# A change to a kernel

A Trainium2 kernel in Tile for eight cores. Each change is traced through the code before it is run; then its result is given, and at the end why.

## The inputs

From the reference program:

~~~python
kernel_name = 'mk_decoder_postln_d1_seqx_r8_e7f242'
~~~

The reference program's inputs, by name, type and shape, before any split over the cores:

~~~text
x: bfloat16 [32, 128, 128]
ctx_1024: bfloat16 [32, 77, 128]
L0_attn_Wq: bfloat16 [128, 128]
L0_attn_bq: bfloat16 [128]
L0_attn_Wk: bfloat16 [128, 128]
L0_attn_bk: bfloat16 [128]
L0_attn_Wv: bfloat16 [128, 128]
L0_attn_bv: bfloat16 [128]
L0_attn_Wo: bfloat16 [128, 128]
L0_attn_bo: bfloat16 [128]
L0_xattn_W_Q: bfloat16 [16, 128, 64]
L0_xattn_W_K: bfloat16 [16, 128, 64]
L0_xattn_W_V: bfloat16 [16, 128, 64]
L0_xattn_W_O: bfloat16 [1024, 128]
L0_ffn_Wr: bfloat16 [128, 8]
L0_ffn_W1: bfloat16 [8, 128, 512]
L0_ffn_b1: bfloat16 [8, 512]
L0_ffn_W2: bfloat16 [8, 512, 128]
L0_ffn_b2: bfloat16 [8, 128]
~~~

## The kernel

This version passes the check below.

~~~python
import concourse.tile as tile
import concourse.bass as bass
from concourse import mybir
from concourse.libnrt import PhysicalAddress, get_dma_mask_from_physical, logical_to_physical_core_id
AF = mybir.ActivationFunctionType
OP = mybir.AluOpType
AX = mybir.AxisListType
F32 = mybir.dt.float32
BF = mybir.dt.bfloat16
F16 = mybir.dt.float16
EPS = 1e-5
ALL8 = ("core_a", "core_b", "hbm")
GROUPS = [list(range(8))]
NB, T, D, S, H, SP = 4, 128, 128, 77, 16, 80
E, DI, NC_ = 8, 512, 10
CAP = 1024
ITERS = 6
def input_shard_spec():
    return {"x": (ALL8, None, None), "ctx_1024": (ALL8, None, None)}
def kernel(tc, ins, outs):
    nc = tc.nc
    out = outs[0]
    V, A, P, T_ = nc.vector, nc.scalar, nc.gpsimd, nc.tensor
    with tc.sbuf_pool(name="sb", bufs=1) as sb, tc.sbuf_pool(name="wk", bufs=2) as wk, \
            tc.psum_pool(name="pbig", bufs=2) as pbig, tc.psum_pool(name="psml", bufs=4) as psml:
        def big(name):
            return pbig.tile([128, 1024], F32, name=name, tag="big")
        def small(name, dt=F32):
            return psml.tile([128, 512 if dt == F32 else 1024], dt, name=name, tag="small")
        x = sb.tile([128, NB, D], BF, name="x")
        nc.sync.dma_start(out=x[:], in_=ins["x"].rearrange("b p f -> p b f"))
        wq = sb.tile([128, 128], BF, name="wq")
        A.dma_start(out=wq[:], in_=ins["L0_attn_Wq"][:, :])
        wkk = sb.tile([128, 128], BF, name="wkk")
        A.dma_start(out=wkk[:], in_=ins["L0_attn_Wk"][:, :])
        bq = sb.tile([128, 1], BF, name="bq")
        nc.sync.dma_start(out=bq[:], in_=ins["L0_attn_bq"][:].unsqueeze(1))
        wo = sb.tile([128, 128], BF, name="wo")
        A.dma_start(out=wo[:], in_=ins["L0_attn_Wo"][:, :])
        wv = sb.tile([128, 128], BF, name="wv")
        nc.sync.dma_start(out=wv[:], in_=ins["L0_attn_Wv"][:, :])
        WK = sb.tile([128, 16, 64], BF, name="WK")
        A.dma_start(out=WK[:], in_=ins["L0_xattn_W_K"].rearrange("h (b i) k -> (h b) i k", i=16))
        WQ = sb.tile([128, 16, 64], BF, name="WQ")
        nc.sync.dma_start(out=WQ[:], in_=ins["L0_xattn_W_Q"].rearrange("h (b i) k -> (h b) i k", i=16))
        ctx = sb.tile([S, NB, D], BF, name="ctx")
        nc.sync.dma_start(out=ctx[:], in_=ins["ctx_1024"].rearrange("b s f -> s b f"))
        bv = sb.tile([128, 1], BF, name="bv")
        nc.sync.dma_start(out=bv[:], in_=ins["L0_attn_bv"][:].unsqueeze(1))
        bo = sb.tile([1, 128], BF, name="bo")
        A.dma_start(out=bo[:], in_=ins["L0_attn_bo"][:].unsqueeze(0))
        WV = sb.tile([128, 16, 64], BF, name="WV")
        A.dma_start(out=WV[:], in_=ins["L0_xattn_W_V"].rearrange("h (b i) k -> (h b) i k", i=16))
        WO = sb.tile([128, 8, 128], BF, name="WO")
        for h2 in range(2):
            nc.sync.dma_start(out=WO[h2 * 64:(h2 + 1) * 64, :, :],
                              in_=ins["L0_xattn_W_O"].rearrange("(g h v) o -> g v h o", g=2, v=64)[h2])
        W1 = sb.tile([128, E, DI], BF, name="W1")
        A.dma_start(out=W1[1:128, :, :], in_=ins["L0_ffn_W1"].rearrange("e p f -> p e f")[1:128, :, :])
        nc.sync.dma_start(out=W1[0:1, :, :], in_=ins["L0_ffn_b1"][:, :].unsqueeze(0))
        W1r = sb.tile([128, E, DI], BF, name="W1r")
        nc.sync.dma_start(out=W1r[1:128, :, :],
                          in_=ins["L0_ffn_W1"].rearrange("e p f -> p e f")[0:1, :, :].to_broadcast([127, E, DI]))
        W2 = sb.tile([128, E, 4, D], BF, name="W2")
        A.dma_start(out=W2[:], in_=ins["L0_ffn_W2"].rearrange("e (p c) f -> p e c f", c=4))
        Wr = sb.tile([128, E], BF, name="Wr")
        nc.sync.dma_start(out=Wr[:], in_=ins["L0_ffn_Wr"][:, :])
        b2 = sb.tile([E, D], BF, name="b2")
        nc.sync.dma_start(out=b2[:], in_=ins["L0_ffn_b2"][:, :])
        A.preload_act_table_set("natural_log_exp_and_others")
        ident = sb.tile([128, 128], BF, name="ident")
        P.memset(ident[:], 1.0)
        P.affine_select(out=ident[:], in_=ident[:], pattern=[[-1, 128]], compare_op=OP.is_equal, fill=0.0, base=0, channel_multiplier=1)
        cpad = sb.tile([128, NB, 336], BF, name="cpad")
        V.memset(cpad[:], 0.0)
        ones1 = sb.tile([1, 128], BF, name="ones1")
        P.memset(ones1[:], 1.0)
        epst = sb.tile([128, 1], F32, name="epst")
        P.memset(epst[:], EPS)
        G = sb.tile([128, NB, H, SP], BF, name="G")
        P.memset(G[:, :, :, S:SP], 0.0)
        Ind = sb.tile([128, 5, 8], BF, name="Ind")
        P.memset(Ind[:], 1.0)
        P.affine_select(out=Ind[:], in_=Ind[:], pattern=[[128, 5], [-SP, 8]], compare_op=OP.is_ge, fill=0.0, base=0, channel_multiplier=1)
        P.affine_select(out=Ind[:], in_=Ind[:], pattern=[[-128, 5], [SP, 8]], compare_op=OP.is_ge, fill=0.0, base=S - 1, channel_multiplier=-1)
        IndT = sb.tile([8, 640], BF, name="IndT")
        P.memset(IndT[:], 1.0)
        P.affine_select(out=IndT[:], in_=IndT[:], pattern=[[1, 640]], compare_op=OP.is_ge, fill=0.0, base=0, channel_multiplier=-SP)
        P.affine_select(out=IndT[:], in_=IndT[:], pattern=[[-1, 640]], compare_op=OP.is_ge, fill=0.0, base=S - 1, channel_multiplier=SP)
        identf = sb.tile([128, 128], F32, name="identf")
        P.tensor_copy(identf[:], ident[:])
        mask16 = sb.tile([128, 16], F16, name="mask16")
        m16v = sb.tile([128, 8, 16], F16, name="m16v")
        P.memset(m16v[:], 1.0)
        P.affine_select(out=m16v[:], in_=m16v[:], pattern=[[-16, 8], [-1, 16]], compare_op=OP.is_equal, fill=0.0, base=0, channel_multiplier=1)
        i16 = sb.tile([128, 16], F32, name="i16")
        for i in range(16):
            P.memset(i16[:, i:i + 1], float(i + 1))
        ip1 = sb.tile([128, 1], F32, name="ip1")
        junk16 = sb.tile([128, 16], F32, name="junk16")
        P.memset(W1r[0:1, :, :], 0.0)
        V.tensor_reduce(mask16[:], m16v[:].rearrange("p j i -> p i j"), axis=AX.X, op=OP.max)
        V.tensor_tensor(junk16[:], i16[:], mask16[:], op=OP.mult)
        V.tensor_reduce(ip1[:], junk16[:], axis=AX.X, op=OP.add)
        scl = sb.tile([128, 1], F32, name="scl")
        P.memset(scl[:], 1.0)
        P.memset(scl[0:1, :], 0.0)
        sbi = sb.tile([128, 1], F32, name="sbi")
        P.memset(sbi[:], 0.0)
        P.memset(sbi[0:1, :], 1.0)
        pxT = small("pxT", BF)
        for b in range(NB):
            T_.transpose(pxT[:, b * 128:(b + 1) * 128], x[:, b, :], ident[:])
        xT = sb.tile([128, NB, 128], BF, name="xT")
        V.tensor_copy(xT[:].rearrange("p b t -> p (b t)"), pxT[:, :512])
        pM = small("pM")
        T_.matmul(pM[:, 0:128], lhsT=wq[:], rhs=wkk[:], start=True, stop=True)
        T_.matmul(pM[:, 128:129], lhsT=wkk[:], rhs=bq[:], start=True, stop=True)
        M = sb.tile([128, 128], BF, name="M")
        A.activation(M[:], pM[:, 0:128], AF.Copy, scale=0.125)
        cb = sb.tile([128, 1], F32, name="cb")
        A.activation(cb[:], pM[:, 128:129], AF.Copy, scale=0.125)
        pY = small("pY")
        T_.matmul(pY[:], lhsT=M[:], rhs=xT[:].rearrange("p b t -> p (b t)"), start=True, stop=True)
        YT = sb.tile([128, NB, 128], BF, name="YT")
        V.tensor_scalar(YT[:].rearrange("p b t -> p (b t)"), pY[:], cb[:], None, op0=OP.add)
        pS = small("pS")
        for b in range(NB):
            T_.matmul(pS[:, b * 128:(b + 1) * 128], lhsT=YT[:, b, :], rhs=xT[:, b, :], start=True, stop=True)
        pwoT = small("pwoT", BF)
        T_.transpose(pwoT[:, 0:128], wo[:], ident[:])
        woT = sb.tile([128, 128], BF, name="woT")
        A.copy(woT[:], pwoT[:, 0:128])
        pWv = small("pWv")
        T_.matmul(pWv[:, 0:128], lhsT=wv[:], rhs=woT[:], start=True, stop=True)
        bvb = sb.tile([128, 128], BF, name="bvb")
        V.tensor_copy(bvb[:], bv[:].to_broadcast([128, 128]))
        T_.matmul(pWv[:, 128:256], lhsT=bvb[:], rhs=woT[:], start=True, stop=False)
        T_.matmul(pWv[:, 128:256], lhsT=ones1[:], rhs=bo[:], start=False, stop=True)
        Wp = sb.tile([128, 128], BF, name="Wp")
        A.copy(Wp[:], pWv[:, 0:128])
        xres = sb.tile([128, NB, 128], F32, name="xres")
        V.tensor_tensor(xres[:], x[:], pWv[:, 128:256].unsqueeze(1).to_broadcast([128, NB, 128]), op=OP.add)
        pV = small("pV")
        for b in range(NB):
            T_.matmul(pV[:, b * 128:(b + 1) * 128], lhsT=xT[:, b, :], rhs=Wp[:], start=True, stop=True)
        Vp = sb.tile([128, NB, 128], BF, name="Vp")
        A.copy(Vp[:].rearrange("p b t -> p (b t)"), pV[:])
        nm = sb.tile([128, NB], F32, name="nm")
        V.tensor_reduce(nm[:], pS[:].rearrange("p (b k) -> p b k", b=NB), axis=AX.X, op=OP.max, negate=True)
        Pb = sb.tile([128, NB, 128], BF, name="Pb")
        sm = sb.tile([128, NB], F32, name="sm")
        for b in range(NB):
            A.activation(Pb[:, b, :], pS[:, b * 128:(b + 1) * 128], AF.Exp, bias=nm[:, b:b + 1], accum_out=sm[:, b:b + 1])
        rs = sb.tile([128, NB], F32, name="rs")
        V.reciprocal(rs[:], sm[:])
        pPT = small("pPT", BF)
        for b in range(NB):
            T_.transpose(pPT[:, b * 128:(b + 1) * 128], Pb[:, b, :], ident[:])
        PT = sb.tile([128, NB, 128], BF, name="PT")
        V.tensor_copy(PT[:].rearrange("p b t -> p (b t)"), pPT[:, :512])
        pO = small("pO")
        for b in range(NB):
            T_.matmul(pO[:, b * 128:(b + 1) * 128], lhsT=PT[:, b, :], rhs=Vp[:, b, :], start=True, stop=True)
        def layernorm(dst, z_list, n, tag):
            mv = sb.tile([128, n, 2], F32, name=f"mv{tag}")
            lr = sb.tile([128, n], F32, name=f"lr{tag}")
            rr = sb.tile([128, n], F32, name=f"rr{tag}")
            for b in range(n):
                st = wk.tile([128, 6], F32, name=f"st{tag}", tag="st")
                V.bn_stats(st[:], z_list[b])
                V.bn_aggr(mv[:, b, :], st[:])
            A.activation(lr[:], mv[:, :, 1], AF.Ln, bias=epst[:])
            A.activation(rr[:], lr[:], AF.Exp, scale=-0.5)
            for b in range(n):
                V.tensor_scalar(dst[b], z_list[b], mv[:, b, 0:1], rr[:, b:b + 1], op0=OP.subtract, op1=OP.mult)
        z1 = sb.tile([128, NB, 128], F32, name="z1")
        for b in range(NB):
            V.scalar_tensor_tensor(z1[:, b, :], pO[:, b * 128:(b + 1) * 128], rs[:, b:b + 1], xres[:, b, :], op0=OP.mult, op1=OP.add)
        x1 = sb.tile([128, NB, 128], BF, name="x1")
        layernorm([x1[:, b, :] for b in range(NB)], [z1[:, b, :] for b in range(NB)], NB, "a")
        px1T = small("px1T", BF)
        x1T = sb.tile([128, NB, 128], BF, name="x1T")
        for b in range(NB):
            T_.transpose(px1T[:, b * 128:(b + 1) * 128], x1[:, b, :], ident[:])
        A.copy(x1T[:].rearrange("p b t -> p (b t)"), px1T[:, :512])
        pcT = small("pcT", BF)
        for b in range(NB):
            T_.transpose(pcT[:, b * 128:b * 128 + S], ctx[:, b, :], ident[0:S, 0:S])
        V.tensor_copy(cpad[:, :, 128:128 + S], pcT[:, :512].rearrange("p (b s) -> p b s", b=NB)[:, :, 0:S])
        evac_flip = [0]
        def evac(o, i, scale=None):
            evac_flip[0] ^= 1
            if evac_flip[0]:
                if scale is None:
                    A.copy(o, i)
                else:
                    A.activation(o, i, AF.Copy, scale=scale)
            else:
                if scale is None:
                    V.tensor_copy(o, i)
                else:
                    V.tensor_scalar(o, i, scale, None, op0=OP.mult)
        def flip(W, name):
            pT = big("pT" + name)
            for i in range(16):
                for g in range(2):
                    T_.matmul(pT[g * 64:(g + 1) * 64, i * 64:(i + 1) * 64], lhsT=W[:, i, :],
                              rhs=ident[:, g * 64:(g + 1) * 64], start=True, stop=True)
            WT = sb.tile([128, 8, 128], BF, name="T" + name)
            src = pT[:].rearrange("p (i h b) -> p h b i", i=16, h=8)
            dst = WT[:].rearrange("p h (b i) -> p h b i", i=16)
            for hh in range(2):
                evac(dst[:, hh * 4:(hh + 1) * 4], src[:, hh * 4:(hh + 1) * 4])
            return WT
        KT = flip(WK, "k")
        QT = flip(WQ, "q")
        VT = flip(WV, "v")
        Aw = sb.tile([128, H, 128], BF, name="Aw")
        Wvo = sb.tile([128, H, 128], BF, name="Wvo")
        for (dst, L, R, scale) in ((Aw, KT, QT, 0.125), (Wvo, VT, WO, None)):
            for q4 in range(4):
                g, hb = q4 // 2, (q4 % 2) * 4
                pA = small("pAw")
                for k in range(4):
                    T_.matmul(pA[:, k * 128:(k + 1) * 128], lhsT=L[g * 64:(g + 1) * 64, hb + k, :],
                              rhs=R[g * 64:(g + 1) * 64, hb + k, :], start=True, stop=True)
                evac(dst[:, q4 * 4:(q4 + 1) * 4, :].rearrange("p h m -> p (h m)"), pA[:], scale)
        for h in range(H):
            pG = small("pG")
            T_.matmul(pG[:, 0:NB * S], lhsT=Aw[:, h, :], rhs=cpad[:, :, 128:128 + S], start=True, stop=True)
            evac(G[:, :, h, 0:S], pG[:, 0:NB * S].rearrange("p (b s) -> p b s", b=NB))
        VO = sb.tile([128, NB, NC_, 128], BF, name="VO")
        for b in range(NB):
            for c0, cn in ((0, 5), (5, 5)):
                pVO = big("pVO")
                for c in range(c0, c0 + cn):
                    hs = [h for h in range(H) if -(S - 1) <= SP * h - 128 * c <= 127]
                    for n, h in enumerate(hs):
                        off = SP * h - 128 * c
                        T_.matmul(pVO[:, (c - c0) * 128:(c - c0 + 1) * 128], lhsT=cpad[:, b, 128 - off:256 - off],
                                  rhs=Wvo[:, h, :], start=(n == 0), stop=(n == len(hs) - 1))
                evac(VO[:, b, c0:c0 + cn, :].rearrange("p c o -> p (c o)"), pVO[:, 0:cn * 128])
        x2z = sb.tile([128, NB, 128], F32, name="x2z")
        for b in range(NB):
            Pn = wk.tile([128, NC_, 128], BF, name="Pn", tag="Pn")
            for hf in range(2):
                pN = big("pN")
                for k in range(2):
                    T_.matmul(pN[:, k * 512:k * 512 + 320], lhsT=x1T[:, b, :],
                              rhs=G[:, b, hf * 8 + 4 * k:hf * 8 + 4 * k + 4, :], start=True, stop=True)
                ngm = wk.tile([128, 8], BF, name="ngm", tag="ngm")
                V.tensor_reduce(ngm[:].rearrange("p (k h) -> p k h", k=2),
                                pN[:].rearrange("p (k c) -> p k c", k=2)[:, :, 0:320].rearrange("p k (h s) -> p k h s", s=SP)[:, :, :, 0:S],
                                axis=AX.X, op=OP.max, negate=True)
                pmT = small("pmT", BF)
                T_.transpose(pmT[0:8, 0:128], ngm[:], ident[:])
                nmT = wk.tile([8, 128], BF, name="nmT", tag="nmT")
                V.tensor_copy(nmT[:], pmT[0:8, 0:128])
                pST = big("pST")
                Gb = G[:, b].rearrange("p h s -> p (h s)")
                for c in range(5):
                    T_.matmul(pST[:, c * 128:(c + 1) * 128], lhsT=Gb[:, (hf * 5 + c) * 128:(hf * 5 + c + 1) * 128],
                              rhs=x1T[:, b, :], start=True, stop=False)
                    T_.matmul(pST[:, c * 128:(c + 1) * 128], lhsT=IndT[:, c * 128:(c + 1) * 128],
                              rhs=nmT[:], start=False, stop=True)
                PX = wk.tile([128, 5, 128], BF, name="PX", tag="PX")
                A.activation(PX[:].rearrange("p c q -> p (c q)"), pST[:, 0:640], AF.Exp)
                pSu = small("pSu")
                for c in range(5):
                    T_.matmul(pSu[0:8, 0:128], lhsT=Ind[:, c, :], rhs=PX[:, c, :], start=(c == 0), stop=(c == 4))
                rc = wk.tile([8, 128], BF, name="rc", tag="rc")
                with nc.allow_low_precision(reason="bf16 softmax normaliser"):
                    V.reciprocal(rc[:], pSu[0:8, 0:128])
                pB = big("pB")
                for c in range(5):
                    T_.matmul(pB[:, c * 128:(c + 1) * 128], lhsT=IndT[:, c * 128:(c + 1) * 128], rhs=rc[:], start=True, stop=True)
                V.tensor_tensor(Pn[:, hf * 5:(hf + 1) * 5, :].rearrange("p c q -> p (c q)"),
                                PX[:].rearrange("p c q -> p (c q)"), pB[:, 0:640], op=OP.mult)
            pX = small("pX")
            for c in range(NC_):
                T_.matmul(pX[:, 0:128], lhsT=Pn[:, c, :], rhs=VO[:, b, c, :], start=(c == 0), stop=(c == NC_ - 1))
            V.tensor_tensor(x2z[:, b, :], pX[:, 0:128], x1[:, b, :], op=OP.add)
        x2 = sb.tile([128, NB, 128], BF, name="x2")
        layernorm([x2[:, b, :] for b in range(NB)], [x2z[:, b, :] for b in range(NB)], NB, "b")
        px2T = small("px2T", BF)
        for b in range(NB):
            T_.transpose(px2T[:, b * 128:(b + 1) * 128], x2[:, b, :], ident[:])
        x2T = sb.tile([128, 512], BF, name="x2T")
        x2M = sb.tile([128, 512], BF, name="x2M")
        A.copy(x2T[:], px2T[:, :512])
        V.tensor_scalar(x2M[:], px2T[:, :512], scl[:], sbi[:], op0=OP.mult, op1=OP.add)
        x2Ts = x2T[:].rearrange("p (n t) -> p t n", t=4)
        pR = small("pR")
        for t in range(4):
            T_.matmul(pR[:, t * 8:(t + 1) * 8], lhsT=x2Ts[:, t, :], rhs=Wr[:], start=True, stop=True)
        rmx = sb.tile([128, 4], F32, name="rmx")
        pR3 = pR[:, 0:32].rearrange("p (t e) -> p t e", t=4)
        V.tensor_reduce(rmx[:], pR3, axis=AX.X, op=OP.max, negate=True)
        rl = sb.tile([128, 4, E], F32, name="rl")
        V.tensor_tensor(rl[:], pR3, rmx[:].unsqueeze(2).to_broadcast([128, 4, E]), op=OP.add)
        re_ = sb.tile([128, 4, E], F32, name="re_")
        A.activation(re_[:].rearrange("p t e -> p (t e)"), rl[:].rearrange("p t e -> p (t e)"), AF.Exp)
        rsum = sb.tile([128, 4], F32, name="rsum")
        V.tensor_reduce(rsum[:], re_[:], axis=AX.X, op=OP.add)
        rrec = sb.tile([128, 4], F32, name="rrec")
        V.reciprocal(rrec[:], rsum[:])
        sc = sb.tile([128, 4, E], F32, name="sc")
        V.tensor_tensor(sc[:], re_[:], rrec[:].unsqueeze(2).to_broadcast([128, 4, E]), op=OP.mult)
        scr = sb.tile([128, 4, E, 16], F32, name="scr")
        V.tensor_copy(scr[:], sc[:].unsqueeze(3).to_broadcast([128, 4, E, 16]))
        pSc = small("pSc")
        for t in range(4):
            T_.transpose(pSc[:, t * 128:(t + 1) * 128], scr[:, t].rearrange("p e i -> p (e i)"), identf[:])
        src = sb.tile([128, 512], F32, name="src")
        V.tensor_copy(src[:], pSc[:])
        keys = sb.tile([128, 512], F32, name="keys")
        with tc.collective(replica_groups=GROUPS, shared_outs=[keys[:]], sems=1) as cc:
            inc = cc.remote_dma_broadcast_einops(keys[:], src[:], remote_sem=cc.sems[0], rearrange="R (S i) f -> S (R i) f")
            cc.wait_inc(cc.sems[0], inc, acquire=[keys[:]])
        W1m = sb.tile([128, E, DI], BF, name="W1m")
        for e in range(E):
            P.tensor_tensor(W1m[:, e, :], W1[:, e, :], W1r[:, e, :], op=OP.subtract)
        y = sb.tile([128, E, 4, 128], BF, name="y")
        for e in range(E):
            hh = wk.tile([128, 4, 512], BF, name="hh", tag="hh")
            wv_ = W1m[:, e, :].rearrange("p (n c) -> p c n", c=4)
            for j in range(2):
                ph = big("ph")
                for k in range(2):
                    T_.matmul(ph[:, k * 512:(k + 1) * 512], lhsT=wv_[:, 2 * j + k, :], rhs=x2M[:], start=True, stop=True)
                A.activation(hh[:, 2 * j:2 * j + 2, :].rearrange("p c n -> p (c n)"), ph[:], AF.Gelu)
            py = small("py")
            for t in range(4):
                for c in range(4):
                    T_.matmul(py[:, t * 128:(t + 1) * 128], lhsT=hh[:, c, :].rearrange("p (n t) -> p t n", t=4)[:, t, :],
                              rhs=W2[:, e, c, :], start=(c == 0), stop=(c == 3))
            V.tensor_copy(y[:, e].rearrange("p t o -> p (t o)"), py[:])
        lo = sb.tile([128, 1], F32, name="lo")
        P.memset(lo[:], 0.0)
        base = sb.tile([128, ITERS + 1], F32, name="base")
        th = sb.tile([128, ITERS + 1], F32, name="th")
        jt = sb.tile([128, ITERS], F32, name="jt")
        los = sb.tile([128, ITERS + 1], F32, name="los")
        P.memset(los[:, 0:1], 0.0)
        cnt = sb.tile([128, ITERS], F16, name="cnt")
        junk = sb.tile([128, 512], BF, name="junk")
        j16 = sb.tile([128, 16], F32, name="j16")
        V.tensor_scalar(th[:, 0:1], ip1[:], 1.0 / 16, None, op0=OP.mult)
        for k in range(ITERS):
            step = 16.0 ** -(k + 1)
            with nc.allow_low_precision(reason="counts up to 512 are exact in fp16"):
                V.tensor_scalar(junk[:], keys[:], th[:, k:k + 1], None, op0=OP.is_ge, op1=OP.add, accum_out=cnt[:, k:k + 1])
            if k + 1 < ITERS:
                V.scalar_tensor_tensor(base[:, k:k + 1], ip1[:], step / 16, los[:, k:k + 1], op0=OP.mult, op1=OP.add)
            pT = small("pTot")
            T_.matmul(pT[:, 0:16], lhsT=cnt[:, k:k + 1].to_broadcast([128, 128]), rhs=mask16[:], start=True, stop=True)
            V.tensor_scalar(j16[:], pT[:, 0:16], float(CAP), None, op0=OP.is_ge, op1=OP.add, accum_out=jt[:, k:k + 1])
            if k + 1 < ITERS:
                V.scalar_tensor_tensor(th[:, k + 1:k + 2], jt[:, k:k + 1], step, base[:, k:k + 1], op0=OP.mult, op1=OP.add)
            V.scalar_tensor_tensor(los[:, k + 1:k + 2], jt[:, k:k + 1], step, los[:, k:k + 1], op0=OP.mult, op1=OP.add)
        tha = sb.tile([128, E, 1], F32, name="tha")
        thm = sb.tile([128, 1], F32, name="thm")
        V.tensor_copy(thm[:], los[:, ITERS:ITERS + 1])
        with tc.collective(replica_groups=GROUPS, shared_outs=[tha[:]], sems=1) as cc:
            inc = cc.remote_dma_broadcast_einops(tha[:], thm[:], remote_sem=cc.sems[0], repeat="R p f -> S p R f")
            cc.wait_inc(cc.sems[0], inc, acquire=[tha[:]])
        msk = sb.tile([128, 4, E], F32, name="msk")
        V.tensor_tensor(msk[:], sc[:], tha[:].rearrange("p e f -> p f e").to_broadcast([128, 4, E]), op=OP.is_ge)
        gt = sb.tile([128, 4, E], F32, name="gt")
        V.tensor_tensor(gt[:], sc[:], msk[:], op=OP.mult)
        gtb = sb.tile([128, 4, E], BF, name="gtb")
        V.tensor_copy(gtb[:], gt[:])
        pgT = small("pgT", BF)
        for t in range(4):
            T_.transpose(pgT[0:8, t * 128:(t + 1) * 128], gtb[:, t, :], ident[:])
        gT = sb.tile([8, 512], BF, name="gT")
        V.tensor_copy(gT[:], pgT[0:8, 0:512])
        pF = small("pF")
        for t in range(4):
            o = pF[:, t * 128:(t + 1) * 128]
            T_.matmul(o, lhsT=x2Ts[:, t, :], rhs=ident[:], start=True, stop=False)
            T_.matmul(o, lhsT=gT[:, t * 128:(t + 1) * 128], rhs=b2[:], start=False, stop=False)
            for e in range(E):
                dg = wk.tile([128, 128], BF, name="dg", tag="dg", bufs=8)
                V.tensor_scalar(dg[:], ident[:], gt[:, t, e:e + 1], None, op0=OP.mult)
                T_.matmul(o, lhsT=dg[:], rhs=y[:, e, t, :], start=False, stop=(e == E - 1))
        zf = sb.tile([128, 4, 128], F32, name="zf")
        A.copy(zf[:].rearrange("p t o -> p (t o)"), pF[:])
        yo = sb.tile([128, 4, 128], BF, name="yo")
        layernorm([yo[:, t, :] for t in range(4)], [zf[:, t, :] for t in range(4)], 4, "c")
        fin = sb.tile([128, 8, 512], BF, name="fin")
        P.memset(fin[:], 0.0)
        with tc.collective(replica_groups=GROUPS, shared_outs=[fin[:]], sems=1) as cc:
            for arm in tc.SwitchCoreId([mybir.EngineType.Pool]):
                r = arm.logical % 8
                base_l = arm.logical - r
                phys = [logical_to_physical_core_id(base_l + k, arm.node_id_4, trn_type="TRN2") for k in range(8)]
                masks = [get_dma_mask_from_physical(ph_, phys[0]) for ph_ in phys]
                pa = PhysicalAddress.from_phys(phys[0])
                cc.remote_dma(fin[:, r, :], yo[:].rearrange("p t o -> p (t o)"), remote_sem=cc.sems[0], pid=pa.pnc,
                              routing_id=pa.rid, dma_engine_mask=masks[r])
                if r == 0:
                    cc.wait_inc(cc.sems[0], sum(bin(m).count("1") for m in masks), acquire=[fin[:]])
        for r2 in range(2):
            eng = nc.sync if r2 == 0 else nc.scalar
            eng.dma_start(out=out.rearrange("(r b) p f -> r (b p f)", r=8)[r2 * 4:(r2 + 1) * 4].rearrange("r (p f) -> p r f", p=128),
                          in_=fin[:, r2 * 4:(r2 + 1) * 4, :])
~~~

## The check

Each version is built for the chip and then run in the instruction-level simulator with its race detector on. The run must end, and the outputs must be finite and agree with the reference within bounds. A version can fail by a data race, a semaphore race, a deadlock, NaN or inf, wrong values, a read of memory that it has not written, or a refusal by the build. The simulator fills memory that was never written with NaN and refuses most reads of bytes that still belong to an earlier tile. Tile gives a tile its slot at its first write; tiles of one tag take their slots in the order in which the code first writes them, while other ready work may be reordered; a deadlock over slots is found when the kernel is built.

## Change 1, to the kernel above

~~~diff
--- before.py
+++ after.py
@@ -15,8 +15,11 @@
 E, DI, NC_ = 8, 512, 10
 CAP = 1024
 ITERS = 6
+LIM = 45.0
 def input_shard_spec():
-    return {"x": (ALL8, None, None), "ctx_1024": (ALL8, None, None)}
+    return {"x": (ALL8, None, None), "ctx_1024": (ALL8, None, None),
+            "L0_xattn_W_K": (ALL8, None, None), "L0_xattn_W_Q": (ALL8, None, None),
+            "L0_xattn_W_V": (ALL8, None, None), "L0_xattn_W_O": (ALL8, None)}
 def kernel(tc, ins, outs):
     nc = tc.nc
     out = outs[0]
@@ -27,46 +30,42 @@
             return pbig.tile([128, 1024], F32, name=name, tag="big")
         def small(name, dt=F32):
             return psml.tile([128, 512 if dt == F32 else 1024], dt, name=name, tag="small")
+        S_ = nc.sync
         x = sb.tile([128, NB, D], BF, name="x")
-        nc.sync.dma_start(out=x[:], in_=ins["x"].rearrange("b p f -> p b f"))
+        S_.dma_start(out=x[:], in_=ins["x"].rearrange("b p f -> p b f"))
         wq = sb.tile([128, 128], BF, name="wq")
         A.dma_start(out=wq[:], in_=ins["L0_attn_Wq"][:, :])
         wkk = sb.tile([128, 128], BF, name="wkk")
-        A.dma_start(out=wkk[:], in_=ins["L0_attn_Wk"][:, :])
+        S_.dma_start(out=wkk[:], in_=ins["L0_attn_Wk"][:, :])
+        WL = sb.tile([128, 3, 2, 64], BF, name="WL")
+        for n, k in enumerate(("K", "Q", "V")):
+            (A, S_, A)[n].dma_start(out=WL[:, n], in_=ins["L0_xattn_W_" + k].rearrange("h m k -> m h k"))
+        WOl = sb.tile([128, 128], BF, name="WOl")
+        S_.dma_start(out=WOl[:], in_=ins["L0_xattn_W_O"][:, :])
         bq = sb.tile([128, 1], BF, name="bq")
-        nc.sync.dma_start(out=bq[:], in_=ins["L0_attn_bq"][:].unsqueeze(1))
+        A.dma_start(out=bq[:], in_=ins["L0_attn_bq"][:].unsqueeze(1))
         wo = sb.tile([128, 128], BF, name="wo")
-        A.dma_start(out=wo[:], in_=ins["L0_attn_Wo"][:, :])
+        S_.dma_start(out=wo[:], in_=ins["L0_attn_Wo"][:, :])
         wv = sb.tile([128, 128], BF, name="wv")
-        nc.sync.dma_start(out=wv[:], in_=ins["L0_attn_Wv"][:, :])
-        WK = sb.tile([128, 16, 64], BF, name="WK")
-        A.dma_start(out=WK[:], in_=ins["L0_xattn_W_K"].rearrange("h (b i) k -> (h b) i k", i=16))
-        WQ = sb.tile([128, 16, 64], BF, name="WQ")
-        nc.sync.dma_start(out=WQ[:], in_=ins["L0_xattn_W_Q"].rearrange("h (b i) k -> (h b) i k", i=16))
+        A.dma_start(out=wv[:], in_=ins["L0_attn_Wv"][:, :])
         ctx = sb.tile([S, NB, D], BF, name="ctx")
-        nc.sync.dma_start(out=ctx[:], in_=ins["ctx_1024"].rearrange("b s f -> s b f"))
+        S_.dma_start(out=ctx[:], in_=ins["ctx_1024"].rearrange("b s f -> s b f"))
         bv = sb.tile([128, 1], BF, name="bv")
-        nc.sync.dma_start(out=bv[:], in_=ins["L0_attn_bv"][:].unsqueeze(1))
+        S_.dma_start(out=bv[:], in_=ins["L0_attn_bv"][:].unsqueeze(1))
         bo = sb.tile([1, 128], BF, name="bo")
-        A.dma_start(out=bo[:], in_=ins["L0_attn_bo"][:].unsqueeze(0))
-        WV = sb.tile([128, 16, 64], BF, name="WV")
-        A.dma_start(out=WV[:], in_=ins["L0_xattn_W_V"].rearrange("h (b i) k -> (h b) i k", i=16))
-        WO = sb.tile([128, 8, 128], BF, name="WO")
-        for h2 in range(2):
-            nc.sync.dma_start(out=WO[h2 * 64:(h2 + 1) * 64, :, :],
-                              in_=ins["L0_xattn_W_O"].rearrange("(g h v) o -> g v h o", g=2, v=64)[h2])
+        S_.dma_start(out=bo[:], in_=ins["L0_attn_bo"][:].unsqueeze(0))
         W1 = sb.tile([128, E, DI], BF, name="W1")
-        A.dma_start(out=W1[1:128, :, :], in_=ins["L0_ffn_W1"].rearrange("e p f -> p e f")[1:128, :, :])
-        nc.sync.dma_start(out=W1[0:1, :, :], in_=ins["L0_ffn_b1"][:, :].unsqueeze(0))
+        S_.dma_start(out=W1[1:128, :, :], in_=ins["L0_ffn_W1"].rearrange("e p f -> p e f")[1:128, :, :])
+        S_.dma_start(out=W1[0:1, :, :], in_=ins["L0_ffn_b1"][:, :].unsqueeze(0))
         W1r = sb.tile([128, E, DI], BF, name="W1r")
-        nc.sync.dma_start(out=W1r[1:128, :, :],
-                          in_=ins["L0_ffn_W1"].rearrange("e p f -> p e f")[0:1, :, :].to_broadcast([127, E, DI]))
+        S_.dma_start(out=W1r[1:128, :, :],
+                     in_=ins["L0_ffn_W1"].rearrange("e p f -> p e f")[0:1, :, :].to_broadcast([127, E, DI]))
+        Wr = sb.tile([128, E], BF, name="Wr")
+        S_.dma_start(out=Wr[:], in_=ins["L0_ffn_Wr"][:, :])
         W2 = sb.tile([128, E, 4, D], BF, name="W2")
-        A.dma_start(out=W2[:], in_=ins["L0_ffn_W2"].rearrange("e (p c) f -> p e c f", c=4))
-        Wr = sb.tile([128, E], BF, name="Wr")
-        nc.sync.dma_start(out=Wr[:], in_=ins["L0_ffn_Wr"][:, :])
+        S_.dma_start(out=W2[:], in_=ins["L0_ffn_W2"].rearrange("e (p c) f -> p e c f", c=4))
         b2 = sb.tile([E, D], BF, name="b2")
-        nc.sync.dma_start(out=b2[:], in_=ins["L0_ffn_b2"][:, :])
+        S_.dma_start(out=b2[:], in_=ins["L0_ffn_b2"][:, :])
         A.preload_act_table_set("natural_log_exp_and_others")
         ident = sb.tile([128, 128], BF, name="ident")
         P.memset(ident[:], 1.0)
@@ -79,14 +78,16 @@
         P.memset(epst[:], EPS)
         G = sb.tile([128, NB, H, SP], BF, name="G")
         P.memset(G[:, :, :, S:SP], 0.0)
-        Ind = sb.tile([128, 5, 8], BF, name="Ind")
+        Ind = sb.tile([128, NC_, H], BF, name="Ind")
         P.memset(Ind[:], 1.0)
-        P.affine_select(out=Ind[:], in_=Ind[:], pattern=[[128, 5], [-SP, 8]], compare_op=OP.is_ge, fill=0.0, base=0, channel_multiplier=1)
-        P.affine_select(out=Ind[:], in_=Ind[:], pattern=[[-128, 5], [SP, 8]], compare_op=OP.is_ge, fill=0.0, base=S - 1, channel_multiplier=-1)
-        IndT = sb.tile([8, 640], BF, name="IndT")
+        P.affine_select(out=Ind[:], in_=Ind[:], pattern=[[128, NC_], [-SP, H]], compare_op=OP.is_ge, fill=0.0, base=0, channel_multiplier=1)
+        P.affine_select(out=Ind[:], in_=Ind[:], pattern=[[-128, NC_], [SP, H]], compare_op=OP.is_ge, fill=0.0, base=S - 1, channel_multiplier=-1)
+        IndT = sb.tile([H, NC_ * 128], BF, name="IndT")
         P.memset(IndT[:], 1.0)
-        P.affine_select(out=IndT[:], in_=IndT[:], pattern=[[1, 640]], compare_op=OP.is_ge, fill=0.0, base=0, channel_multiplier=-SP)
-        P.affine_select(out=IndT[:], in_=IndT[:], pattern=[[-1, 640]], compare_op=OP.is_ge, fill=0.0, base=S - 1, channel_multiplier=SP)
+        P.affine_select(out=IndT[:], in_=IndT[:], pattern=[[1, NC_ * 128]], compare_op=OP.is_ge, fill=0.0, base=0, channel_multiplier=-SP)
+        P.affine_select(out=IndT[:], in_=IndT[:], pattern=[[-1, NC_ * 128]], compare_op=OP.is_ge, fill=0.0, base=S - 1, channel_multiplier=SP)
+        onesc = sb.tile([H, 1], BF, name="onesc")
+        P.memset(onesc[:], 1.0)
         identf = sb.tile([128, 128], F32, name="identf")
         P.tensor_copy(identf[:], ident[:])
         mask16 = sb.tile([128, 16], F16, name="mask16")
@@ -108,6 +109,28 @@
         sbi = sb.tile([128, 1], F32, name="sbi")
         P.memset(sbi[:], 0.0)
         P.memset(sbi[0:1, :], 1.0)
+        wx = sb.tile([128, 512], BF, name="wx")
+        pWT = small("pWT", BF)
+        for n in range(3):
+            T_.transpose(pWT[:, n * 128:(n + 1) * 128], WL[:, n].rearrange("p h k -> p (h k)"), ident[:])
+        WT = sb.tile([128, 3, 128], BF, name="WT")
+        V.tensor_copy(WT[:].rearrange("p n m -> p (n m)"), pWT[:, 0:384])
+        pAV = small("pAV")
+        for k in range(2):
+            T_.matmul(pAV[:, k * 128:(k + 1) * 128], lhsT=WT[k * 64:(k + 1) * 64, 0, :], rhs=WT[k * 64:(k + 1) * 64, 1, :], start=True, stop=True)
+        for k in range(2):
+            T_.matmul(pAV[:, 256 + k * 128:256 + (k + 1) * 128], lhsT=WT[k * 64:(k + 1) * 64, 2, :], rhs=WOl[k * 64:(k + 1) * 64, :], start=True, stop=True)
+        A.activation(wx[:, 0:256], pAV[:, 0:256], AF.Copy, scale=0.125)
+        A.copy(wx[:, 256:512], pAV[:, 256:512])
+        Aw = sb.tile([128, H, 128], BF, name="Aw")
+        Wvo = sb.tile([128, H, 128], BF, name="Wvo")
+        AwR = Aw[:].rearrange("p (r k) m -> p r (k m)", r=8)
+        WvoR = Wvo[:].rearrange("p (r k) m -> p r (k m)", r=8)
+        with tc.collective(replica_groups=GROUPS, shared_outs=[AwR, WvoR], sems=2) as cc:
+            i0 = cc.remote_dma_broadcast_einops(AwR, wx[:, 0:256], remote_sem=cc.sems[0], repeat="R p f -> S p R f")
+            i1 = cc.remote_dma_broadcast_einops(WvoR, wx[:, 256:512], remote_sem=cc.sems[1], repeat="R p f -> S p R f")
+            cc.wait_inc(cc.sems[0], i0, acquire=[AwR])
+            cc.wait_inc(cc.sems[1], i1, acquire=[WvoR])
         pxT = small("pxT", BF)
         for b in range(NB):
             T_.transpose(pxT[:, b * 128:(b + 1) * 128], x[:, b, :], ident[:])
@@ -201,95 +224,113 @@
                     V.tensor_copy(o, i)
                 else:
                     V.tensor_scalar(o, i, scale, None, op0=OP.mult)
-        def flip(W, name):
-            pT = big("pT" + name)
-            for i in range(16):
-                for g in range(2):
-                    T_.matmul(pT[g * 64:(g + 1) * 64, i * 64:(i + 1) * 64], lhsT=W[:, i, :],
-                              rhs=ident[:, g * 64:(g + 1) * 64], start=True, stop=True)
-            WT = sb.tile([128, 8, 128], BF, name="T" + name)
-            src = pT[:].rearrange("p (i h b) -> p h b i", i=16, h=8)
-            dst = WT[:].rearrange("p h (b i) -> p h b i", i=16)
-            for hh in range(2):
-                evac(dst[:, hh * 4:(hh + 1) * 4], src[:, hh * 4:(hh + 1) * 4])
-            return WT
-        KT = flip(WK, "k")
-        QT = flip(WQ, "q")
-        VT = flip(WV, "v")
-        Aw = sb.tile([128, H, 128], BF, name="Aw")
-        Wvo = sb.tile([128, H, 128], BF, name="Wvo")
-        for (dst, L, R, scale) in ((Aw, KT, QT, 0.125), (Wvo, VT, WO, None)):
-            for q4 in range(4):
-                g, hb = q4 // 2, (q4 % 2) * 4
-                pA = small("pAw")
-                for k in range(4):
-                    T_.matmul(pA[:, k * 128:(k + 1) * 128], lhsT=L[g * 64:(g + 1) * 64, hb + k, :],
-                              rhs=R[g * 64:(g + 1) * 64, hb + k, :], start=True, stop=True)
-                evac(dst[:, q4 * 4:(q4 + 1) * 4, :].rearrange("p h m -> p (h m)"), pA[:], scale)
-        for h in range(H):
-            pG = small("pG")
-            T_.matmul(pG[:, 0:NB * S], lhsT=Aw[:, h, :], rhs=cpad[:, :, 128:128 + S], start=True, stop=True)
-            evac(G[:, :, h, 0:S], pG[:, 0:NB * S].rearrange("p (b s) -> p b s", b=NB))
-        VO = sb.tile([128, NB, NC_, 128], BF, name="VO")
-        for b in range(NB):
-            for c0, cn in ((0, 5), (5, 5)):
-                pVO = big("pVO")
-                for c in range(c0, c0 + cn):
-                    hs = [h for h in range(H) if -(S - 1) <= SP * h - 128 * c <= 127]
-                    for n, h in enumerate(hs):
-                        off = SP * h - 128 * c
-                        T_.matmul(pVO[:, (c - c0) * 128:(c - c0 + 1) * 128], lhsT=cpad[:, b, 128 - off:256 - off],
-                                  rhs=Wvo[:, h, :], start=(n == 0), stop=(n == len(hs) - 1))
-                evac(VO[:, b, c0:c0 + cn, :].rearrange("p c o -> p (c o)"), pVO[:, 0:cn * 128])
-        x2z = sb.tile([128, NB, 128], F32, name="x2z")
-        for b in range(NB):
-            Pn = wk.tile([128, NC_, 128], BF, name="Pn", tag="Pn")
-            for hf in range(2):
-                pN = big("pN")
-                for k in range(2):
-                    T_.matmul(pN[:, k * 512:k * 512 + 320], lhsT=x1T[:, b, :],
-                              rhs=G[:, b, hf * 8 + 4 * k:hf * 8 + 4 * k + 4, :], start=True, stop=True)
-                ngm = wk.tile([128, 8], BF, name="ngm", tag="ngm")
-                V.tensor_reduce(ngm[:].rearrange("p (k h) -> p k h", k=2),
-                                pN[:].rearrange("p (k c) -> p k c", k=2)[:, :, 0:320].rearrange("p k (h s) -> p k h s", s=SP)[:, :, :, 0:S],
-                                axis=AX.X, op=OP.max, negate=True)
-                pmT = small("pmT", BF)
-                T_.transpose(pmT[0:8, 0:128], ngm[:], ident[:])
-                nmT = wk.tile([8, 128], BF, name="nmT", tag="nmT")
-                V.tensor_copy(nmT[:], pmT[0:8, 0:128])
-                pST = big("pST")
-                Gb = G[:, b].rearrange("p h s -> p (h s)")
-                for c in range(5):
-                    T_.matmul(pST[:, c * 128:(c + 1) * 128], lhsT=Gb[:, (hf * 5 + c) * 128:(hf * 5 + c + 1) * 128],
-                              rhs=x1T[:, b, :], start=True, stop=False)
-                    T_.matmul(pST[:, c * 128:(c + 1) * 128], lhsT=IndT[:, c * 128:(c + 1) * 128],
-                              rhs=nmT[:], start=False, stop=True)
-                PX = wk.tile([128, 5, 128], BF, name="PX", tag="PX")
-                A.activation(PX[:].rearrange("p c q -> p (c q)"), pST[:, 0:640], AF.Exp)
-                pSu = small("pSu")
-                for c in range(5):
-                    T_.matmul(pSu[0:8, 0:128], lhsT=Ind[:, c, :], rhs=PX[:, c, :], start=(c == 0), stop=(c == 4))
-                rc = wk.tile([8, 128], BF, name="rc", tag="rc")
-                with nc.allow_low_precision(reason="bf16 softmax normaliser"):
-                    V.reciprocal(rc[:], pSu[0:8, 0:128])
-                pB = big("pB")
-                for c in range(5):
-                    T_.matmul(pB[:, c * 128:(c + 1) * 128], lhsT=IndT[:, c * 128:(c + 1) * 128], rhs=rc[:], start=True, stop=True)
-                V.tensor_tensor(Pn[:, hf * 5:(hf + 1) * 5, :].rearrange("p c q -> p (c q)"),
-                                PX[:].rearrange("p c q -> p (c q)"), pB[:, 0:640], op=OP.mult)
-            pX = small("pX")
-            for c in range(NC_):
-                T_.matmul(pX[:, 0:128], lhsT=Pn[:, c, :], rhs=VO[:, b, c, :], start=(c == 0), stop=(c == NC_ - 1))
-            V.tensor_tensor(x2z[:, b, :], pX[:, 0:128], x1[:, b, :], op=OP.add)
-        x2 = sb.tile([128, NB, 128], BF, name="x2")
-        layernorm([x2[:, b, :] for b in range(NB)], [x2z[:, b, :] for b in range(NB)], NB, "b")
-        px2T = small("px2T", BF)
-        for b in range(NB):
-            T_.transpose(px2T[:, b * 128:(b + 1) * 128], x2[:, b, :], ident[:])
+        for h2 in range(8):
+            pG = big("pG")
+            for k in range(2):
+                T_.matmul(pG[:, k * 512:k * 512 + NB * S], lhsT=Aw[:, h2 * 2 + k, :], rhs=cpad[:, :, 128:128 + S], start=True, stop=True)
+            for k in range(2):
+                evac(G[:, :, h2 * 2 + k, 0:S], pG[:, k * 512:k * 512 + NB * S].rearrange("p (b s) -> p b s", b=NB))
+        VO = sb.tile([128, NB * NC_, 128], BF, name="VO")
+        for g in range(5):
+            pVO = big("pVO")
+            for i in range(8):
+                b, c = divmod(g * 8 + i, NC_)
+                hs = [h for h in range(H) if -(S - 1) <= SP * h - 128 * c <= 127]
+                for n, h in enumerate(hs):
+                    off = SP * h - 128 * c
+                    T_.matmul(pVO[:, i * 128:(i + 1) * 128], lhsT=cpad[:, b, 128 - off:256 - off],
+                              rhs=Wvo[:, h, :], start=(n == 0), stop=(n == len(hs) - 1))
+            evac(VO[:, g * 8:(g + 1) * 8, :].rearrange("p c o -> p (c o)"), pVO[:])
         x2T = sb.tile([128, 512], BF, name="x2T")
         x2M = sb.tile([128, 512], BF, name="x2M")
-        A.copy(x2T[:], px2T[:, :512])
-        V.tensor_scalar(x2M[:], px2T[:, :512], scl[:], sbi[:], op0=OP.mult, op1=OP.add)
+        Gr = [G[:, b].rearrange("p h s -> p (h s)") for b in range(NB)]
+        def finish_pair(pr, pX):
+            xx = wk.tile([128, 2, 128], BF, name="xx", tag="xx")
+            layernorm([xx[:, k, :] for k in range(2)], [pX[:, k * 128:(k + 1) * 128] for k in range(2)], 2, f"b{pr}")
+            pt = small("px2T", BF)
+            for k in range(2):
+                T_.transpose(pt[:, k * 128:(k + 1) * 128], xx[:, k, :], ident[:])
+            A.copy(x2T[:, pr * 256:(pr + 1) * 256], pt[:, 0:256])
+            V.tensor_scalar(x2M[:, pr * 256:(pr + 1) * 256], pt[:, 0:256], scl[:], sbi[:], op0=OP.mult, op1=OP.add)
+        PX = sb.tile([128, NB * NC_, 128], BF, name="PX")
+        lns = sb.tile([H, NB, 128], F32, name="lns")
+        def scores(g):
+            pST = big("pST")
+            for i in range(8):
+                b, c = divmod(g * 8 + i, NC_)
+                T_.matmul(pST[:, i * 128:(i + 1) * 128], lhsT=Gr[b][:, c * 128:(c + 1) * 128], rhs=x1T[:, b, :], start=True, stop=True)
+            A.activation(PX[:, g * 8:(g + 1) * 8, :].rearrange("p c q -> p (c q)"), pST[:], AF.Exp)
+        def normalise(b):
+            pSu = small("pSu")
+            for c in range(NC_):
+                T_.matmul(pSu[0:H, 0:128], lhsT=Ind[:, c, :], rhs=PX[:, b * NC_ + c, :], start=(c == 0), stop=(c == NC_ - 1))
+            A.activation(lns[:, b, :], pSu[0:H, 0:128], AF.Ln)
+            rc = wk.tile([H, 128], BF, name="rc", tag="rc")
+            A.activation(rc[:], lns[:, b, :], AF.Exp, scale=-1.0)
+            for c0, cn in ((0, 4), (4, 4), (8, 2)):
+                pB = small("pB")
+                for c in range(cn):
+                    T_.matmul(pB[:, c * 128:(c + 1) * 128], lhsT=IndT[:, (c0 + c) * 128:(c0 + c + 1) * 128], rhs=rc[:], start=True, stop=True)
+                ap = PX[:, b * NC_ + c0:b * NC_ + c0 + cn, :].rearrange("p c q -> p (c q)")
+                V.tensor_tensor(ap, ap, pB[:, 0:cn * 128], op=OP.mult)
+        def pv(b, pX, k):
+            o = pX[:, k * 128:(k + 1) * 128]
+            T_.matmul(o, lhsT=x1T[:, b, :], rhs=ident[:], start=True, stop=False)
+            for c in range(NC_):
+                T_.matmul(o, lhsT=PX[:, b * NC_ + c, :], rhs=VO[:, b * NC_ + c, :], start=False, stop=(c == NC_ - 1))
+        scores(0)
+        scores(1)
+        scores(2)
+        normalise(0)
+        scores(3)
+        normalise(1)
+        scores(4)
+        pXs = small("pX")
+        pv(0, pXs, 0)
+        normalise(2)
+        pv(1, pXs, 1)
+        finish_pair(0, pXs)
+        normalise(3)
+        pXs = small("pX")
+        pv(2, pXs, 0)
+        pv(3, pXs, 1)
+        bad = sb.tile([H, 1], F32, name="bad")
+        junkb = sb.tile([H, NB * 128], BF, name="junkb")
+        lsq = sb.tile([H, NB * 128], F32, name="lsq")
+        lf = lns[:].rearrange("p b q -> p (b q)")
+        P.tensor_tensor(lsq[:], lf, lf, op=OP.mult)
+        V.tensor_scalar(junkb[:], lsq[:], LIM * LIM, None, op0=OP.is_le, op1=OP.add, accum_out=bad[:])
+        badb = sb.tile([H, 1], BF, name="badb")
+        V.tensor_scalar(badb[:], bad[:], float(NB * 128), None, op0=OP.is_lt)
+        pbd = small("pbd")
+        T_.matmul(pbd[0:1, 0:1], lhsT=onesc[:], rhs=badb[:], start=True, stop=True)
+        flag = sb.tile([1, 1], mybir.dt.int32, name="flag")
+        V.tensor_copy(flag[:], pbd[0:1, 0:1])
+        finish_pair(1, pXs)
+        rv = nc.values_load(flag[0:1, 0:1], min_val=0, max_val=H)
+        with tc.If(rv > 0):
+            for pr in range(2):
+                pXf = small("pXf")
+                for k2 in range(2):
+                    b = pr * 2 + k2
+                    ngm = wk.tile([128, H], BF, name="ngm", tag="ngm")
+                    for h0, hn in ((0, 6), (6, 6), (12, 4)):
+                        pN = small("pN")
+                        T_.matmul(pN[:, 0:hn * SP], lhsT=x1T[:, b, :], rhs=Gr[b][:, h0 * SP:(h0 + hn) * SP], start=True, stop=True)
+                        V.tensor_reduce(ngm[:, h0:h0 + hn], pN[:, 0:hn * SP].rearrange("p (h s) -> p h s", s=SP)[:, :, 0:S],
+                                        axis=AX.X, op=OP.max, negate=True)
+                    pmT = small("pmT", BF)
+                    T_.transpose(pmT[0:H, 0:128], ngm[:], ident[:])
+                    nmT = wk.tile([H, 128], BF, name="nmT", tag="nmT")
+                    V.tensor_copy(nmT[:], pmT[0:H, 0:128])
+                    for c in range(NC_):
+                        pST = small("pSTf")
+                        T_.matmul(pST[:, 0:128], lhsT=Gr[b][:, c * 128:(c + 1) * 128], rhs=x1T[:, b, :], start=True, stop=False)
+                        T_.matmul(pST[:, 0:128], lhsT=IndT[:, c * 128:(c + 1) * 128], rhs=nmT[:], start=False, stop=True)
+                        A.activation(PX[:, b * NC_ + c, :], pST[:, 0:128], AF.Exp)
+                    normalise(b)
+                    pv(b, pXf, k2)
+                finish_pair(pr, pXf)
         x2Ts = x2T[:].rearrange("p (n t) -> p t n", t=4)
         pR = small("pR")
         for t in range(4):
@@ -318,24 +359,6 @@
         with tc.collective(replica_groups=GROUPS, shared_outs=[keys[:]], sems=1) as cc:
             inc = cc.remote_dma_broadcast_einops(keys[:], src[:], remote_sem=cc.sems[0], rearrange="R (S i) f -> S (R i) f")
             cc.wait_inc(cc.sems[0], inc, acquire=[keys[:]])
-        W1m = sb.tile([128, E, DI], BF, name="W1m")
-        for e in range(E):
-            P.tensor_tensor(W1m[:, e, :], W1[:, e, :], W1r[:, e, :], op=OP.subtract)
-        y = sb.tile([128, E, 4, 128], BF, name="y")
-        for e in range(E):
-            hh = wk.tile([128, 4, 512], BF, name="hh", tag="hh")
-            wv_ = W1m[:, e, :].rearrange("p (n c) -> p c n", c=4)
-            for j in range(2):
-                ph = big("ph")
-                for k in range(2):
-                    T_.matmul(ph[:, k * 512:(k + 1) * 512], lhsT=wv_[:, 2 * j + k, :], rhs=x2M[:], start=True, stop=True)
-                A.activation(hh[:, 2 * j:2 * j + 2, :].rearrange("p c n -> p (c n)"), ph[:], AF.Gelu)
-            py = small("py")
-            for t in range(4):
-                for c in range(4):
-                    T_.matmul(py[:, t * 128:(t + 1) * 128], lhsT=hh[:, c, :].rearrange("p (n t) -> p t n", t=4)[:, t, :],
-                              rhs=W2[:, e, c, :], start=(c == 0), stop=(c == 3))
-            V.tensor_copy(y[:, e].rearrange("p t o -> p (t o)"), py[:])
         lo = sb.tile([128, 1], F32, name="lo")
         P.memset(lo[:], 0.0)
         base = sb.tile([128, ITERS + 1], F32, name="base")
@@ -365,6 +388,32 @@
         with tc.collective(replica_groups=GROUPS, shared_outs=[tha[:]], sems=1) as cc:
             inc = cc.remote_dma_broadcast_einops(tha[:], thm[:], remote_sem=cc.sems[0], repeat="R p f -> S p R f")
             cc.wait_inc(cc.sems[0], inc, acquire=[tha[:]])
+        W1m = sb.tile([128, E, DI], BF, name="W1m")
+        y = sb.tile([128, E, 4, 128], BF, name="y")
+        for e in range(E):
+            P.tensor_tensor(W1m[:, e, :], W1[:, e, :], W1r[:, e, :], op=OP.subtract)
+        hhs = {}
+        def w2(e):
+            hh = hhs.pop(e)
+            py = small("py")
+            for t in range(4):
+                for c in range(4):
+                    T_.matmul(py[:, t * 128:(t + 1) * 128], lhsT=hh[:, c, :].rearrange("p (n t) -> p t n", t=4)[:, t, :],
+                              rhs=W2[:, e, c, :], start=(c == 0), stop=(c == 3))
+            V.tensor_copy(y[:, e].rearrange("p t o -> p (t o)"), py[:])
+        for e in range(E):
+            hh = wk.tile([128, 4, 512], BF, name="hh", tag="hh", bufs=3)
+            hhs[e] = hh
+            wv_ = W1m[:, e, :].rearrange("p (n c) -> p c n", c=4)
+            for j in range(2):
+                ph = big("ph")
+                for k in range(2):
+                    T_.matmul(ph[:, k * 512:(k + 1) * 512], lhsT=wv_[:, 2 * j + k, :], rhs=x2M[:], start=True, stop=True)
+                A.activation(hh[:, 2 * j:2 * j + 2, :].rearrange("p c n -> p (c n)"), ph[:], AF.Gelu)
+            if e:
+                w2(e - 1)
+        w2(E - 1)
+        A.preload_act_table_set("natural_log_exp_and_others")
         msk = sb.tile([128, 4, E], F32, name="msk")
         V.tensor_tensor(msk[:], sc[:], tha[:].rearrange("p e f -> p f e").to_broadcast([128, 4, E]), op=OP.is_ge)
         gt = sb.tile([128, 4, E], F32, name="gt")
~~~

### Trace

1. Hunks, in diff order.
 - `input_shard_spec`: W_K, W_Q, W_V and W_O become sharded over eight cores; `LIM` is added.
 - Loads: `WL [128,3,2,64]` and `WOl [128,128]` replace `WK/WQ/WV/WO`; the other loads only change queue.
 - `Ind` grows to `[128,10,16]`, `IndT` to `[16,1280]`; `onesc [16,1]` is new.
 - New weight block: `pWT`, `WT`, `pAV` (tag small, one bank), `wx`, and a collective with two semaphores into `Aw` and `Wvo`.
 - `G`, `VO`: `big` tiles holding two heads and eight chunks.
 - Attention: `scores`, `normalise`, `pv`, `finish_pair`, without a max subtraction; then `flag`, `values_load` and a `tc.If` fallback.
 - The FFN moves below the threshold search; `hh` gets 3 buffers; a table preload follows.

2. Shard shapes. W_K was viewed as `h (b i) k` with 16 heads of 128 by 64, so each core now holds `[2,128,64]`. `"h m k -> m h k"` gives `[128,2,64]`, equal to `WL[:, n]`. W_O has 16*64 = 1024 rows, so each core gets 128, equal to `WOl`. Rows 64k to 64k+63 belong to local head k. Shapes close.

3. Transposes. `pWT` is bf16 and takes three 128-column outputs, 768 bytes of one bank. Each input is `[128,128]` with columns `(h k)`, so `WT[k*64:(k+1)*64, n, :]` holds head k with its inner index on partitions. Product 0 is K times Q transposed, as `KT`, `QT` gave; product 2 uses V and `WOl`, as `VT`, `WO` gave. Values are right if the matmuls land.

4. Landing in `pAV`. The line is `T_.matmul(pAV[:, k * 128:(k + 1) * 128], lhsT=WT[k * 64:(k + 1) * 64, 0, :], rhs=WT[k * 64:(k + 1) * 64, 1, :], ...)`.
 - k=0: operands on partitions 0-63, rows 0-63 of the array; output on partitions 0-127, bytes 0-511.
 - k=1: operands on partitions 64-127, rows 64-127; output on partitions 0-127, bytes 512-1023.
 - The V pair then repeats rows 0-63 (bytes 1024-1535) and rows 64-127 (bytes 1536-2047).
 `pAV` is `[128, 512]` fp32, exactly 2 KiB: one bank. All four writes hit it on all four quadrants.
 Can the two row halves run together? The Trainium skill's PSUM page says that different row tiles may not access one bank at the same time, that the ISA does not restrict it, and that two TensorE writes from different row tiles of one tiling mode into one bank and quadrant raise the collision error, or give silently wrong sums at tiny widths. These are 64-row tiles of one mode, 128 columns each.

5. Does anything order k=0 before k=1? They are adjacent on TensorE, write disjoint columns, and share no data. No wait stands between them. Queue order gives in-order starts and completions, but the TensorE page says matmuls of distinct row groups run concurrently, with starts a few nanoseconds apart, so in-order issue leaves them overlapping. Tile adds only queue order for two TensorE instructions in a bank.
 The removed code kept these apart: with `g = q4 // 2`, each `pAw` tile had all four products from one row half, and the next `pAw` was another slot and bank. The new tile mixes both halves. This is a PSUM bank conflict at k=0/k=1, and again at 1/2 and 2/3.

6. Other matmuls with few rows. `IndT` and `rc` start at partition 0 with 16 rows, so consecutive ones share one row tile. In the fallback, a 128-row matmul is followed by a 16-row one at row 0; both use row group 0, so they are not disjoint row tiles. `onesc` has one matmul. No further case of step 4.

7. The collective. `AwR` is `[128,8,256]`, with r from `(r k)`, so rank r lands at heads 2r and 2r+1, matching the shards. `repeat="R p f -> S p R f"` with f=256 fills 8*256 = 2048 elements. Each transfer has its own semaphore, and both waits acquire their view before `Aw` or `Wvo` is read. No shared count; closes.

8. `G` and `VO`. `h2*2+k` runs 0,1 to 14,15. `pG` puts head k at k*512, 308 columns, one bank each. `divmod(g*8+i, 10)`: g=0 gives (0,0) to (0,7); g=2 gives (1,6) to (2,3); g=4 gives (3,2) to (3,9). Groups open and close in sequence, so a later `start` clears only bits of completed sums. Closes.

9. Softmax order. `scores(0..2)` fill chunks 0-23; `normalise(0)` needs 0-9 and `normalise(1)` 10-19. `scores(3)` reaches 31 before `normalise(2)` needs 20-29; `scores(4)` reaches 39 before `normalise(3)`. Columns 77-79 of each head are zero in `G`, give exp 1, are excluded by `Ind` and zeroed through `IndT`. Closes.

10. Slots of tag small, four in all. `pX` is first written in `pv(0)` and held through `normalise(2)`, which cycles `pSu` and three `pB` through the three others; each is released by its reader. `pXf` is first written at `pv`, after the fallback's earlier temporaries; the second trip holds it and leaves three slots. No cycle appears.

11. `pv` adds `x1T.T @ ident`, which is `x1`, so the residual survives. `finish_pair` reads `pX` as the single PSUM tensor of each vector instruction. `pr*256` fills columns 0-255 and 256-511 of `x2T` and `x2M`. `mvb0` names recur under one buffer; the earlier uses end first. Closes.

12. Overflow guard. The compare `lsq <= 2025` counts 4*128 = 512 entries per head; a large or infinite log fails it and sets `flag`, after which the fallback rewrites `PX`, `x2T` and `x2M`. The accumulator `bad` is F32, so only `junkb` is bf16. GpSimd reads SBUF only in `lsq`. Whether the builder objects to `junkb` cannot be read from the printed lines. No finding.

13. FFN. `hh` 0 and 1 are live when `w2(0)` runs; three buffers cover that. `w2(E - 1)` pops the last. The `W1m` subtractions precede every use. Closes.

14. Weighing. Step 4 stands alone: neighbouring matmuls from row halves 0 and 64 write one bank on the same quadrants with nothing to separate them, early and on every core. It is met before anything later. The values would otherwise be right, so the remaining chance of passing rests on the checker not treating these two TensorE writes as a conflict. The forecast is a PSUM bank conflict in `pAV`.

Verdict before the run: it fails with a data race (chance of passing: 30 in 100).

### Result

The version failed with a data race.

~~~text
concourse.bass_interp.WorkerRaceCondition: Worker process crashed during simulation: 1 (exit code 1), 2 (exit code 1), 3 (exit code 1), 5 (exit code 1), 6 (exit code 1), 8 (exit code 1)
Worker 1 raised bass_rust.PsumBankConflict: PSUM bank conflict (core 0): PE WRITE(pAV_205) and the earlier PE WRITE(pAV_205) both use PSUM bank 7, partitions 0-31, and nothing orders them: the earlier instruction is PE instruction #8 and engine PE is only synchronized with PE instructions through #6. PSUM collision: two Tensor Engine matmuls from different row tiles (stationary operands at SBUF partitions 0 and 64, tiling mode 64x128) write the same PSUM bank quadrant (partitions 0-127 and 0-127) without ordering. The PE array runs different row tiles of one tiling mode concurrently; on trn2 t [cut]
Prior Instruction I-206 :  PE Matmult out=[dt.float32@pAV_205_set:[[512, 128], [1, 128]]] in=[dt.bfloat16@WT_203_set+128:[[384, 64], [1, 128]], dt.bfloat16@WT_203_set:[[384, 64], [1, 128]]] start_tensor_calc=True stop_tensor_calc=True tile_size=(64, 128) tile_position=(0, 0) ldweights=False  layer=timed_kernel
Current Instruction I-207 :  PE Matmult out=[dt.float32@pAV_205_set+128:[[512, 128], [1, 128]]] in=[dt.bfloat16@WT_203_set+24704:[[384, 64], [1, 128]], dt.bfloat16@WT_203_set+24576:[[384, 64], [1, 128]]] start_tensor_calc=True stop_tensor_calc=True tile_size=(64, 128) tile_position=(64, 0) ldweights=False  layer=timed_kernel
Prior Instruction Traceback:
File "kernel.py", line 120, in kernel
T_.matmul(pAV[:, k * 128:(k + 1) * 128], lhsT=WT[k * 64:(k + 1) * 64, 0, :], rhs=WT[k * 64:(k + 1) * 64, 1, :], start=True, stop=True)
~~~

## Trying a fix

Steps 4 and 5 found it: I-206 and I-207 are the k=0 and k=1 matmuls of the first product, tile positions (0, 0) and (64, 0), in bank 7. The V pair repeats the mixture. Each row half needs its own bank; a two-bank `big` tile supplies that.

~~~diff
--- before.py
+++ after.py
@@ -116,11 +116,12 @@
         WT = sb.tile([128, 3, 128], BF, name="WT")
         V.tensor_copy(WT[:].rearrange("p n m -> p (n m)"), pWT[:, 0:384])
-        pAV = small("pAV")
+        pAV = big("pAV")
         for k in range(2):
-            T_.matmul(pAV[:, k * 128:(k + 1) * 128], lhsT=WT[k * 64:(k + 1) * 64, 0, :], rhs=WT[k * 64:(k + 1) * 64, 1, :], start=True, stop=True)
+            T_.matmul(pAV[:, k * 512:k * 512 + 128], lhsT=WT[k * 64:(k + 1) * 64, 0, :], rhs=WT[k * 64:(k + 1) * 64, 1, :], start=True, stop=True)
         for k in range(2):
-            T_.matmul(pAV[:, 256 + k * 128:256 + (k + 1) * 128], lhsT=WT[k * 64:(k + 1) * 64, 2, :], rhs=WOl[k * 64:(k + 1) * 64, :], start=True, stop=True)
-        A.activation(wx[:, 0:256], pAV[:, 0:256], AF.Copy, scale=0.125)
-        A.copy(wx[:, 256:512], pAV[:, 256:512])
+            T_.matmul(pAV[:, k * 512 + 128:k * 512 + 256], lhsT=WT[k * 64:(k + 1) * 64, 2, :], rhs=WOl[k * 64:(k + 1) * 64, :], start=True, stop=True)
+        pAVk = pAV[:].rearrange("p (k c) -> p k c", k=2)
+        A.activation(wx[:, 0:256].rearrange("p (k m) -> p k m", k=2), pAVk[:, :, 0:128], AF.Copy, scale=0.125)
+        A.copy(wx[:, 256:512].rearrange("p (k m) -> p k m", k=2), pAVk[:, :, 128:256])
         Aw = sb.tile([128, H, 128], BF, name="Aw")
         Wvo = sb.tile([128, H, 128], BF, name="Wvo")
~~~

Row half 0 now writes only the first 2 KiB bank of `pAV` and row half 1 only the second, so no two row tiles meet in a bank. The two strided reads fill `wx` in its old order. PSUM space is unchanged, since `big` already owns two-bank slots. The remaining risk is a later fault in the guard, the `tc.If` fallback or the collective that the early crash hid; a pass is the likelier end. Chance of passing: 77 in 100.

The patched version passed the check.

The run confirms that giving each row half its own bank of `pAV` removes the conflict, and that the guard, the collective and the `tc.If` code raise no other fault in this check. Nothing printed shows whether `flag` was set, so the pass does not show that the body of `tc.If` was executed. The patch cures the fault without a wait, so the two row halves stay free to overlap. It gives up one small thing: `pAV` now holds a two-bank `big` slot instead of a `small` one.

## Why change 1 failed

The deciding rule is on the PSUM page of the Trainium skill: different row tiles of one tiling mode must not write one bank and quadrant at the same time, and disjoint columns do not help.

The fault exists on the chip too: the page gives error 1004, measured for such writes at four or more fp32 columns per matmul, and these have 128. This kernel on a chip: not run. In the first kernel each `pAw` used a single `g`, hence a single row half per bank.

The trace in hindsight. The forecast was right, and steps 4 and 5 decided it.

Step 1 is slightly off in "the other loads only change queue": `Wr` stays on the sync queue and moves ahead of `W2`, which does no harm.

Step 10 holds when "the second trip" is read as the k2=1 trip: `pXf` is first written at the k2=0 `pv(b, pXf, k2)` and is held through the k2=1 work, which leaves three slots. Its "No cycle appears" agrees with the patched version passing.

Step 12 left the builder's view of `junkb` open; the simulation was reached, so the build accepted it. The doubt in step 14, whether the checker treats the writes as a conflict, is settled: it does.

To carry over. When matmuls with operands of 64 rows or fewer are packed into one PSUM tile, check the start partition of each stationary operand: different row tiles of one tiling mode that write the same output quadrant need different banks, or ordering between them, even when their columns are disjoint.
